# A change to a kernel

A Trainium2 kernel in raw Bass. Each change is traced through the code before it is run; then its result is given, and at the end why.

## The inputs

The reference program's inputs, by name, type and shape:

~~~text
x: float32 [6250, 256]
src: int32 [206250]
dst: int32 [206250]
L0_gnn_W: float32 [256, 256]
L0_gnn_att_src: float32 [4, 64]
L0_gnn_att_dst: float32 [4, 64]
L0_gnn_bias: float32 [256]
L0_ffn_ln_w: float32 [256]
L0_ffn_ln_b: float32 [256]
L0_ffn_W: float32 [256, 256]
L0_ffn_b: float32 [256]
~~~

## The kernel

This version passes the check below. Parts that the changes do not touch are left out, as marked.

~~~python
import itertools
import concourse.bass as bass
from concourse import mybir
from contextlib import ExitStack
F32 = mybir.dt.float32
I32 = mybir.dt.int32
I16 = mybir.dt.int16
U32 = mybir.dt.uint32
U16 = mybir.dt.uint16
BF16 = mybir.dt.bfloat16
ALU = mybir.AluOpType
ACT = mybir.ActivationFunctionType
AX = mybir.AxisListType
N, C, H, HID = 6250, 256, 4, 64
E_IN = 206250
P = 128
NT = -(-N // P)
# ... lines 18 to 21 left out
HR = HID + 1
SUMS = H * HR
ROW = SUMS + H
# ... lines 25 to 43 left out
QT = 7
NQ = NT // QT
assert NQ * QT == NT
# ... lines 47 to 55 left out
FT = [0, 4, 8, 14, 21, 28, 35, 42, NT]
NF = len(FT) - 1
FRONT = 3
JOIN = FT[FRONT] // CH
assert FT[FRONT] == CH * JOIN
OWN_ACT = [2, 0, 3]
assert all(b - a == QT for a, b in zip(FT[FRONT:], FT[FRONT + 1:]))
HS = 100.0
class Plan:
    def __init__(self, fetch, pace, below, share, norm, own, scale, step, mean, root, ready, every):
        n = QT
        self.at = dict(fetch=(fetch, pace, n), below=(below, 1, 1), share=(share, 1, 1), norm=(norm, 1, 1), own=(own, step, n),
                       scale=(scale, step, n), join=(scale + 1, step, n), both=(scale + 2, step, n),
                       spread=(scale + 3, step, n), mean=(mean, 1, 1), root=(root, 1, 1), ready=(ready, every, n))
# ... lines 70 to 72 left out
PLANS = {FRONT: Plan(-QT, 1, 3, 9, 7, 13, 9, 3, 32, 37, 39, 1)}
for b in range(FRONT + 1, NF):
    q = 24 + 80 * (b - FRONT - 1)
# ... lines 76 to 83 left out
def ready_at(j):
    t = min(CH * j + CH, NT) - 1
    if t < FT[FRONT - 1]:
        return 0
    if t < FT[FRONT]:
        return THIRD
    b = (t - FT[FRONT]) // QT + FRONT
    first, every, _ = PLANS[b].at["ready"]
    return first + every * (t - FT[b]) + 1
ALL = ITERS * NC
FAR0, EARLY = 42, 48
ROUND, APART, WIDE, THIRD = FT[FRONT - 1] // CH, JOIN, 10, 4
FAVOUR = 8
def passes():
    left, last, made = [ITERS] * NC, [-ALL] * NC, []
    for q in range(ALL):
        apart = ROUND if q < THIRD else APART if q < EARLY else WIDE
        free = [j for j in range(NC) if left[j] and ready_at(j) <= q and q - last[j] >= apart]
# ... lines 102 to 162 left out
    def add(self, ins):
        self.n += 1
        return ins.then_inc(self.sem, 1)
    def mark(self):
        return self.base + self.n
    def wait(self, mark=None):
# ... lines 169 to 204 left out
def part_tiles(b):
    return b * QT, (b + 1) * QT
# ... lines 207 to 210 left out
def node_rows(ap, t0, t1):
    pieces = []
    for p0, p1 in ((0, FULL // 16 * 16), (FULL // 16 * 16, FULL)):
        pieces.append((p0, p1, t0, t1, ap[p0 * NT:p1 * NT, :].rearrange("(p i) c -> p i c", i=NT)[:, t0:t1, :]))
    n = min(max(REST - t0, 0), t1 - t0)
    if n:
        pieces.append((FULL, P, t0, t0 + n, ap[FULL * NT + t0:FULL * NT + t0 + n, :].rearrange("(a i) c -> a i c", a=1)))
    return pieces
def build(nc, x, src, dst, gW, att_src, att_dst, gbias, ln_w, ln_b, fW, fb, out):
# ... lines 220 to 227 left out
    with ExitStack() as ctx:
        sb = lambda name, shape, dt=F32: ctx.enter_context(nc.sbuf_tensor(name, shape, dt))
        sem = lambda name: ctx.enter_context(nc.semaphore(name))
        res = dict(
            ident=sb("ident", [P, P]),
            ones=sb("ones", [P, P]),
            X=sb("X", [P, NT, C]),
            half_neg=sb("half_neg", [P, NT]),
            bst=sb("bst", [P, NT, 6]),
            mv=sb("mv", [P, NT, 2]),
            ve=sb("ve", [P, NT]),
            rstd=sb("rstd", [P, NT]),
# ... lines 240 to 246 left out
            WT=sb("WT", [P, 2, C]),
            b100=sb("b100", [P, C]),
# ... lines 249 to 272 left out
def attention(nc, sem, res, dram, x, src, dst, gW, att_src, att_dst, gbias, ln_w, ln_b, fW, fb):
    ident, ones, X, mv, rstd, ve = (res[n] for n in ("ident", "ones", "X", "mv", "rstd", "ve"))
# ... lines 275 to 281 left out
    with ExitStack() as ctx:
        sb = lambda name, shape, dt=F32: ctx.enter_context(nc.sbuf_tensor(name, shape, dt))
# ... lines 284 to 290 left out
        HROW = 2 * QT * ROW
        assert HROW + RL * SB // 2 <= 2 * T * ROW
        hrow = early[:, 0:HROW].rearrange("p (a t f) -> p a t f", a=2, t=QT)
# ... lines 294 to 302 left out
        part = sb("part", [P, 1])
# ... lines 304 to 323 left out
        RS = sb("RS", [P, 2, H, HR, T])
        flat, flat1 = (RS[:, n, :, :, :].rearrange("p h f t -> p (h f t)") for n in range(2))
        assert CW + JB * 512 // 2 + 4 * P + C <= SUMS * T
# ... lines 327 to 329 left out
        gbb = flat1[:, SUMS * T - C:SUMS * T]
        ends = [0, *itertools.accumulate((2 * C, 2 * WID, 2 * WID, 2 * C, 4 * C))]
        assert ends[-1] <= SUMS * T
# ... lines 333 to 335 left out
        lnwb = sb("lnwb", [P, C])
        lnbb = sb("lnbb", [P, C])
        brow = sb("brow", [P, ROW])
        fWs = sb("fWs", [P, 2, C])
        fWr = sb("fWr", [P, 2, C])
# ... lines 341 to 347 left out
        last_row, fixed, earlier = (spare[:, 4 * H * P + n * ROW:4 * H * P + (n + 1) * ROW] for n in range(3))
# ... lines 349 to 352 left out
        keep = sb("keep", [P, 2, HR, T])
# ... lines 354 to 360 left out
        psum = ctx.enter_context(nc.psum_tensor("psum", [P, 8 * 512], F32))
        bank = [psum[:, i * 512:(i + 1) * 512] for i in range(8)]
# ... lines 363 to 365 left out
        ps_fill = [psum[:, n * 2048:n * 2048 + CW] for n in range(2)]
        assert SUMS * T <= 7 * 512
        ps_m, ps_w = psum[:, 0:SUMS * T].rearrange("p (h f t) -> p h f t", h=H, t=T), bank[7][:, 0:H * L]
# ... lines 369 to 440 left out
        def sync_prepare(sp):
# ... lines 442 to 447 left out
            for b in range(NQ):
                if b == REST // QT:
                    sp.wait_ge(s_xpad, 1)
                for p0, p1, t0, t1, rows in node_rows(x, *part_tiles(b)):
                    sp.dma_start(X[p0:p1, t0:t1, :], rows).then_inc(s_x[b], 16)
# ... lines 453 to 462 left out
            for b in range(NQ):
                sp.wait_ge(s_hrow, (b + 1) * QT)
                sp.dma_start(haug.rearrange("(p i) c -> p i c", i=NT)[:, b * QT:(b + 1) * QT, :],
# ... lines 466 to 481 left out
        def scalar_prepare(act):
# ... lines 483 to 491 left out
            def count_blocks(i):
                if i >= JB:
                    act.wait_ge(s_sign, i - JB + 1)
                nc.scalar.activation(junk1[:, i % JB, :], ps_last[:, :], ACT.Sign, bias=nid_half[:, i:i + 1], scale=-1.0,
                                     accum_out=sign1[:, i:i + 1]).then_inc(s_sign, 1)
            def copy_x(t):
# ... lines 498 to 500 left out
                nc.scalar.activation(xT[:, t % 2, :, :], ps_xt[t % 2][:, 0:C].rearrange("p (k n) -> p k n", k=2),
                                     ACT.Copy).then_inc(s_xtc, 1)
            def logits(t):
                act.wait_ge(s_h, t + 1)
                act.wait_ge(s_rstd, t + 1)
                nc.scalar.activation(adsum[:, t, :], ps_h[t % HB][:, ROW:WID], ACT.Copy, scale=rstd[:, t:t + 1]).then_inc(s_adsum, 1)
# ... lines 507 to 510 left out
            for i0, i1 in zip(BATCH, BATCH[1:]):
                for i in range(i0, i1):
                    count_blocks(i)
                act.wait_ge(s_sign, i1)
                nc.scalar.activation(cidx[:, i0:i1], sign1[:, i0:i1], ACT.Copy, scale=0.5, bias=NSB / 2).then_inc(s_cidx, 1)
# ... lines 516 to 520 left out
        def scalar_attend(act):
            def resets(k):
                u = k % R
                return nc.scalar.activation(by_head(reset[:, u, 0:H * L])[:, :, 1:L],
                                            ZC[:, k * T:(k + 1) * T].unsqueeze(1).to_broadcast([P, H, T]), ACT.Copy)
            def keeps(k):
                wait_count(act, s_sums, H * (k - 1))
                nc.scalar.activation(keep[:, k % 2, :, 1:T], KEEP[:, k * T + 1:(k + 1) * T].unsqueeze(1).to_broadcast([P, HR, T - 1]),
                                     ACT.Copy)
            def weights(k):
                u = k % R
                act.wait_ge(s_el, k + 1)
                nc.scalar.activation(decay[:, u, :].unsqueeze(2), by_head(el[:, k % 2, :])[:, :, 0:1], ACT.Exp, bias=ZC[:, k * T:k * T + 1])
                nc.scalar.activation(ps_w, el[:, k % 2, :], ACT.Exp).then_inc(s_w, 1)
                nc.scalar.activation(G[:, u, :, SUMS:ROW], by_head(bm[:, u, :])[:, :, 1:L].rearrange("p h t -> p t h"),
                                     ACT.Copy)
            def sums_out(k):
                for h in range(H):
                    act.wait_ge(s_sums, H * k + h + 1)
                    last = nc.scalar.activation(G[:, k % R, :, h * HR:(h + 1) * HR].rearrange("p t f -> p f t"),
# ... lines 541 to 562 left out
        def gpsimd_prepare(pool):
# ... lines 564 to 577 left out
            g.memset(nullrow[:, SUMS:ROW], NEG).then_inc(s_pads, 1)
# ... lines 579 to 589 left out
            def root(b):
                t0, t1 = b * QT, (b + 1) * QT
                pool.wait_ge(s_stats, b + 1)
                ch.wait()
                g.tensor_tensor(rstd[:, t0:t1], ve[:, t0:t1], half_neg[:, t0:t1], ALU.pow).then_inc(s_rstd, QT)
            for i in range(NS):
                find_row(i)
                if i >= QT + 2 and (i - 2) % QT == 0:
                    root((i - 2) // QT - 1)
# ... lines 599 to 626 left out
        def vector_prepare(dve):
# ... lines 628 to 634 left out
            v.memset(brow[:, 0:SUMS], 1.0)
            ch.add(v.memset(brow[:, SUMS:ROW], 0.0))
# ... lines 637 to 640 left out
            ch.add(v.tensor_copy(part[:, :], part_i[:, :]))
            ch.wait()
            v.tensor_scalar(ident[:, :], iota_k[:, :], part[:, :], None, ALU.is_equal)
            ch.add(v.tensor_scalar(tri[:, :], iota_k[:, :], part[:, :], None, ALU.is_lt))
# ... lines 645 to 648 left out
            for j in range(4):
                last = v.tensor_scalar(lastd[:, j, :], ident[:, :], lasts[:, j:j + 1], None, ALU.mult)
# ... lines 651 to 654 left out
            for k in range(2):
                for a in range(2):
                    last = v.tensor_tensor(wprod[:, k, a, :], W[:, k, :], attb[:, a, :], ALU.mult)
            ch.add(last)
            ch.wait()
            for k in range(2):
                for a in range(2):
                    last = v.tensor_reduce(W2[:, k, SUMS + a * H:SUMS + (a + 1) * H],
# ... lines 663 to 665 left out
            for k in range(2):
                v.tensor_copy(W2[:, k, 0:SUMS].rearrange("p (h f) -> p h f", h=H)[:, :, 0:HID],
                              W[:, k, :].rearrange("p (h f) -> p h f", h=H))
            v.tensor_copy(brow[:, 0:SUMS].rearrange("p (h f) -> p h f", h=H)[:, :, 0:HID],
                          gbb[:, :].rearrange("p (h f) -> p h f", h=H))
            ch.wait()
            v.tensor_tensor(W2[:, :, ROW + H:WID], W2[:, :, SUMS:ROW], W2[:, :, ROW:ROW + H],
# ... lines 673 to 679 left out
            def stats(t):
                b = t // QT
                if t % QT == 0:
                    dve.wait_ge(s_x[b], 48 if t < REST else 32)
                ins = v.bn_stats(bst[:, t, :], X[:, t, :])
                if t % QT == QT - 1:
                    ch.add(ins)
                    ch.wait()
                    t0, t1 = b * QT, (b + 1) * QT
                    for t in range(t0, t1):
                        last = v.bn_aggr(mv[:, t, :], bst[:, t, :])
                    ch.add(last)
                    ch.wait()
                    v.tensor_scalar(ve[:, t0:t1], mv[:, t0:t1, 1], EPS, None, ALU.add).then_inc(s_stats, 1)
            def rows(t):
                b = t // QT
                dve.wait_ge(s_adsum, t + 1)
                if b >= 2 and t % QT == 0:
                    dve.wait_ge(s_hst[b % 2], 16 * (b // 2))
                v.scalar_tensor_tensor(out=hrow[:, b % 2, t % QT, :], in0=ps_h[t % HB][:, 0:ROW], scalar=rstd[:, t:t + 1],
                                       in1=brow[:, :], op0=ALU.mult, op1=ALU.add).then_inc(s_hrow, 1)
            dve.wait_ge(s_colsum, 1)
            for k in range(2):
                last = v.scalar_tensor_tensor(out=W2c[:, k, :], in0=ps_b[:, 0:WID], scalar=-1.0 / C, in1=W2[:, k, :],
                                              op0=ALU.mult, op1=ALU.add)
            last.then_inc(s_center, 1)
            for t in range(QT):
                stats(t)
            LAG = 40
            for t in range(NT + LAG):
                if t < NS:
                    count_edges(t)
                if t + QT < NT:
                    stats(t + QT)
                if t == NS - 1:
                    dve.wait_ge(s_cnt2, NS)
                    ch.add(v.scalar_tensor_tensor(out=begin[:, :], in0=sign1[:, :], scalar=SB / 2.0, in1=cnt2[:, :],
                                                  op0=ALU.mult, op1=ALU.add))
# ... lines 718 to 725 left out
                    ch.add(v.tensor_tensor(where[:, :, :], where[:, :, :], some[:, :].unsqueeze(1).to_broadcast([P, 2, NT]), ALU.mult))
# ... lines 727 to 738 left out
            v.tensor_scalar(ZC[:, :], KEEP[:, :], -1.0, -NEG, ALU.add, ALU.mult).then_inc(s_init, 1)
            ch.add(v.scalar_tensor_tensor(out=e1[:, :], in0=part[:, :], scalar=float(CW), in1=e1[:, :],
                                          op0=ALU.mult, op1=ALU.add))
# ... lines 742 to 745 left out
            ch.add(v.tensor_tensor(meq[:, :], meq[:, :], tri[:, :], ALU.mult))
            ch.wait()
            v.tensor_scalar(maskneg[:, :], meq[:, :], -1.0, -NEG, ALU.add, ALU.mult)
            v.scalar_tensor_tensor(out=eself[:, :, :], in0=adsum[:, :, H:2 * H], scalar=SLOPE, in1=adsum[:, :, H:2 * H],
                                   op0=ALU.mult, op1=ALU.max)
            dve.wait_ge(s_wf, 16 * 4)
            for k in range(2):
                v.tensor_tensor(fWr[:, k, :], fWs[:, k, :], lnwb[:, :], ALU.mult)
                last = v.tensor_tensor(wprod[:, k, 0, :], fWs[:, k, :], lnbb[:, :], ALU.mult)
# ... lines 755 to 759 left out
            v.tensor_scalar(rowmean[:, :], rowmean[:, :], 1.0 / C, None, ALU.mult)
            ch.add(v.tensor_tensor(bcol[:, :], bcol[:, :], fbc[:, :], ALU.add))
            ch.wait()
            for k in range(2):
                v.tensor_scalar(fWr[:, k, :], fWr[:, k, :], rowmean[:, k:k + 1], HS, ALU.subtract, ALU.mult)
                last = v.tensor_scalar(bdiag[:, k, :], ident[:, :], bcol[:, k:k + 1], HS, ALU.mult, ALU.mult)
            last.then_inc(s_center, 1)
            dve.wait_ge(s_wt, 1)
            for a in range(2):
                v.tensor_copy(WT[:, a, :], ps_xt[a][:, 0:C])
            ch.add(v.tensor_copy(b100[:, :], ps_b[:, 0:C]))
# ... lines 771 to 773 left out
            for h in range(H):
                dve.wait_ge(s_head, h + 1)
                v.tensor_tensor_scan(AD[:, h, :], KEEP[:, :], ps_fill[h % 2], 0.0, ALU.mult, ALU.add).then_inc(s_fill, 1)
        def vector_attend(dve):
# ... lines 778 to 780 left out
            def logit_sum(k):
# ... lines 782 to 785 left out
                ch.add(v.tensor_tensor(z[:, k % 2, :, :], G[:, u, :, SUMS:ROW].rearrange("p t h -> p h t"),
                                       AD[:, :, k * T:(k + 1) * T], ALU.add))
                done["z"] = ch.mark()
            def logit_leaky(k):
                u = k % R
                ch.wait(done["z"])
                ch.add(v.scalar_tensor_tensor(out=by_head(lz[:, u, :])[:, :, 1:L], in0=z[:, k % 2, :, :], scalar=SLOPE,
                                              in1=z[:, k % 2, :, :], op0=ALU.mult, op1=ALU.max))
# ... lines 794 to 813 left out
            def messages(k):
                u = k % R
                dve.wait_ge(s_w, k + 1)
                for h in range(H):
                    wait_count(dve, s_sums, H * (k - 1) + h + 1)
                    w = by_head(ps_w)[:, h, 1:L].unsqueeze(2).to_broadcast([P, T, HR])
                    last = v.tensor_tensor(ps_m[:, h, :, :].rearrange("p f t -> p t f"), G[:, u, :, h * HR:(h + 1) * HR], w, ALU.mult)
                ch.add(last)
                done["msg"] = ch.mark()
            def carry_in(k):
                ch.wait(done["msg"])
                dve.wait_ge(s_sums, H * k)
                for h in range(H):
                    first = ps_m[:, h, :, 0:1]
                    last = v.scalar_tensor_tensor(out=first, in0=RS[:, (k - 1) % 2, h, :, T - 1:T], scalar=decay[:, k % R, h:h + 1],
                                                  in1=first, op0=ALU.mult, op1=ALU.add)
                ch.add(last)
                done["msg"] = ch.mark()
            def sums_of(k, h):
# ... lines 833 to 835 left out
                v.tensor_tensor_scan(RS[:, k % 2, h, :, :].rearrange("p f t -> p (f t)"), keep[:, k % 2, :, :].rearrange("p f t -> p (f t)"),
                                     ps_m[:, h, :, :].rearrange("p f t -> p (f t)"), 0.0, ALU.mult, ALU.add).then_inc(s_sums, 1)
# ... lines 838 to 851 left out
        def tensor_prepare(pe):
# ... lines 853 to 860 left out
            def transposes(t):
                if t % QT == 0:
                    pe.wait_ge(s_x[t // QT], 48 if t < REST else 32)
# ... lines 864 to 906 left out
        def tensor_fix(pe):
# ... lines 908 to 914 left out
            for h in range(H):
                last = nc.tensor.matmul(ps_tsum[:, h * HR:(h + 1) * HR], twT[:, h, :], tail[:, h * HR:(h + 1) * HR],
                                        start=True, stop=True)
            last.then_inc(s_tsum, 1)
        def vector_fix(dve):
            ch = Chain(dve, s_dfix)
            v = nc.vector
            heads = lambda ap: ap[:, 0:SUMS].rearrange("p (h f) -> p h f", h=H)
            dve.wait_ge(s_tail, 1)
            for h in range(H):
                last = v.tensor_scalar(tdiag[:, h, :], ident[:, :], tail[:, SUMS + h:SUMS + h + 1], None, ALU.mult)
            last.then_inc(s_tdiag, 1)
            dve.wait_ge(s_trow, 1)
            ch.add(v.tensor_tensor(tm, ps_trow.rearrange("p (h q) -> p h q", h=H),
                                   maskneg[:, :].unsqueeze(1).to_broadcast([P, H, P]), ALU.add))
# ... lines 930 to 932 left out
            v.tensor_tensor(tm, tm, tmax.unsqueeze(2).to_broadcast([P, H, P]), ALU.subtract).then_inc(s_tlog, 1)
            dve.wait_ge(s_e1, 16)
            ch.add(v.tensor_tensor(emax, tmax, last_row[:, SUMS:ROW], ALU.max))
            ch.wait()
            v.tensor_tensor(ediff[:, 0, :], last_row[:, SUMS:ROW], emax, ALU.subtract)
            v.tensor_tensor(ediff[:, 1, :], tmax, emax, ALU.subtract).then_inc(s_ediff, 1)
            v.tensor_copy(fixed[:, SUMS:ROW], emax)
            dve.wait_ge(s_escale, 1)
            v.tensor_tensor(heads(fixed), heads(last_row), escale[:, 0, :].unsqueeze(2).to_broadcast([P, H, HR]), ALU.mult)
            dve.wait_ge(s_tsum, 1)
            ch.add(v.tensor_tensor(heads(earlier), heads(ps_tsum), escale[:, 1, :].unsqueeze(2).to_broadcast([P, H, HR]), ALU.mult))
            ch.wait()
            v.tensor_tensor(fixed[:, 0:SUMS], fixed[:, 0:SUMS], earlier[:, 0:SUMS], ALU.add).then_inc(s_fixed, 1)
        def sync(sp):
            sync_prepare(sp)
            with nc.allow_non_contiguous_dma(reason="a step's indices of each partition"):
                for turn in range(2):
                    load_idx(sp, turn)
                for q in range(FLY):
                    sp.wait_ge(s_scat[q], 16 * ((NT - q + FLY - 1) // FLY))
                sp.dma_start(raw[:, :, :], adz[0:EPAD, :].rearrange("(p c) h -> p c h", c=CW)).then_inc(s_raw, 16)
                sync_attend(sp)
        def gpsimd(pool):
            gpsimd_prepare(pool)
            gpsimd_attend(pool)
            gpsimd_fix(pool)
        def scalar(act):
            scalar_prepare(act)
            act.wait_ge(s_init, 2)
            scalar_attend(act)
            scalar_fix(act)
        def vector(dve):
            vector_prepare(dve)
            vector_attend(dve)
            vector_fix(dve)
        def tensor(pe):
            tensor_prepare(pe)
            tensor_fix(pe)
        return sync, gpsimd, scalar, vector, tensor, s_merged
def scan_ffn(nc, sem, res, dram, out, s_merged):
    ident, mv, rstd, nmr, ve, bst, half_neg = (res[n] for n in ("ident", "mv", "rstd", "nmr", "ve", "bst", "half_neg"))
    X, WT, b100, eself, end_idx = (res[n] for n in ("X", "WT", "b100", "eself", "end_idx"))
    haug, sums = dram["haug"], dram["sums"]
    with ExitStack() as ctx:
        sb = lambda name, shape, dt=F32: ctx.enter_context(nc.sbuf_tensor(name, shape, dt))
        Hs = sb("Hs", [P, NT, C])
        own = sb("own", [P, 2, QT, ROW])
        S = sb("S", [P, 2, QT, ROW])
        th, h1, hs = (sb(n, [P, RT, CH * C]) for n in ("th", "h1", "hs"))
        h2, h2T = (sb(n, [P, RX, CH * C]) for n in ("h2", "h2T"))
        turned = nc.dram_tensor("turned", (RX, P, 2 * CH * C), U16).ap()
        apart = sb("apart", [P, 2, 2, QT, H])
        share = sb("share", [P, 2, 2, QT, H])
        spare = sb("spare", [P, 1])
        den = sb("den", [P, 2, QT, H])
        part = sb("partw", [P, 2, 2, QT, H])
        cst = sb("cst", [P, RV, CH, 9])
        cmv = sb("cmv", [P, RV, CH, 2])
        rs = sb("rs", [P, RV, CH])
        nmean = sb("nmean", [P, NT])
        psum = ctx.enter_context(nc.psum_tensor("ps", [P, 8 * 512], F32))
        assert FT[1] * C == 2 * 512 == (FT[2] - FT[1]) * C and (FT[3] - FT[2]) * C == 3 * 512
        ps_sum = [psum[:, n * 512:m * 512] for n, m in ((4, 6), (6, 8), (0, 3))]
        ps_g = [psum[:, n * 512:(n + 1) * 512] for n in (3, 7, 0, 1, 2)]
# ... lines 997 to 1002 stand in the diff
        s_below = sem("s_below")
        s_share = sem("s_share")
        s_part = sem("s_part")
        s_ownw = sem("s_ownw")
        s_ownt = sem("s_ownt")
        s_weighted = sem("s_weighted")
        s_joined = sem("s_joined")
        s_taken = sem("s_taken")
        s_scaled = sem("s_scaled")
        s_agg = sem("s_agg")
        s_added = sem("s_added")
        s_x1var = sem("s_x1var")
        s_x1root = sem("s_x1root")
        s_norm = sem("s_norm")
        s_ready = sem("s_ready")
        s_aff = sem("s_aff")
        s_tanh = sem("s_tanh")
        s_add = sem("s_add")
        s_silu = sem("s_silu")
        s_ve = sem("s_ve")
        s_r = sem("s_r")
        s_xp = sem("s_xp")
        s_h2T = sem("s_h2T")
        s_prod = sem("s_prod")
        s_dffn = sem("s_dffn")
        s_bn = sem("s_bn")
        s_pffn = sem("s_pffn")
        s_split = sem("s_split")
        s_sent = [sem(f"s_sent{n}") for n in range(RT)]
        s_turned = [sem(f"s_turned{n}") for n in range(RX)]
        s_fin = sem("s_fin")
        s_out = sem("s_out")
        FIRST, MID, LAST = 0, 1, 2
        def chunk_rows(ap, j, w):
            return ap[:, j * CH:j * CH + w, :].rearrange("p a c -> p (a c)")
        def iterate(step, after):
            for q in range(ALL + after):
                step(At(q))
        def pieces(b):
            n = FT[b + 1] - FT[b]
            if b == FRONT - 1:
                return [(0, QT - n // 2, 0, n // 2), (1, QT - n // 2, n // 2, n)]
            if b == FRONT:
                return [(0, 0, 0, FT[1]), (1, 0, FT[1], n)]
            return [(b % 2, 0, 0, n)]
        def tiles_before(b):
            return QT * (b - FRONT)
        def sync(sp):
            def own_rows(b):
                t0, t1 = FT[b:b + 2]
                sp.dma_start(own[:, b % 2, 0:t1 - t0, :], haug.rearrange("(p i) c -> p i c", i=NT)[:, t0:t1, :]).then_inc(s_own[b], 16)
            def send(q):
                sp.wait_ge(s_split, FARS[q.n])
                wait_count(sp, s_turned[q.u], 16 * (TURNED[q.n] - 1))
                sp.dma_start(turned[q.u, :, :], hs[:, q.t, :].bitcast(U16)).then_inc(s_sent[q.t], 16)
            def turn(q):
                sp.wait_ge(s_sent[q.t], 16 * SENT[q.n])
                wait_count(sp, s_prod, q.n + 1 - RX)
                sp.dma_start_transpose(h2T[:, q.u, :].bitcast(U16).rearrange("p (b n) -> p b n", n=2 * P),
                                       turned[q.u, :, :].rearrange("p (l c) -> (p l) c", l=2)).then_inc(s_turned[q.u], 16)
            parts = [0]
            def store(j):
                sp.wait_ge(s_fin, FINISHED[j])
                for p0, p1, t0, t1, rows in node_rows(out, j * CH, min((j + 1) * CH, NT)):
                    sp.dma_start(rows, X[p0:p1, t0:t1, :]).then_inc(s_out, 16)
                    parts[0] += 1
            sp.wait_ge(s_merged, 16)
            for b in range(FRONT + 2):
                if b == 2:
                    sp.wait_ge(s_scaled, 1)
                if b > 2:
                    sp.wait_ge(s_agg, b - 2)
                own_rows(b)
            def own_row(b, i):
                t = FT[b] + i
                sp.wait_ge(s_joined, tiles_before(b - 2) + i + 1)
                sp.dma_start(own[:, b % 2, i, :], haug.rearrange("(p i) c -> p i c", i=NT)[:, t, :]).then_inc(s_own[b], 16)
            loads = {}
            for b in range(FRONT + 2, NF):
                first, every, count = PLANS[b - 2].at["join"]
                for i in range(count):
                    loads[first + every * i + 4] = b, i
            def step(p):
# ... lines 1086 to 1096 left out
        def gpsimd(pool):
# ... lines 1098 to 1100 left out
            def end_row(b, i):
                t = FT[b] + i
                wait_count(pool, s_S[t % FLY], 16 * (t // FLY))
                if b == FRONT and i in (0, FT[1]):
                    pool.wait_ge(s_scaled, 1 if i == 0 else 2)
                if b == FRONT + 1 and i == 0:
                    pool.wait_ge(s_scaled, FRONT)
                if b == FRONT + 1 and i < FT[1]:
                    pool.wait_ge(s_weighted, i + 1)
                if i == 0 and b >= FRONT + 2:
                    pool.wait_ge(s_weighted, tiles_before(b - 1))
                n, slot, first, _ = next(piece for piece in pieces(b) if piece[2] <= i < piece[3])
                pool.indirect_dma_start(out=S[:, n, slot + i - first, :], out_offset=None, in_=sums[:, :],
                                        in_offset=bass.IndirectOffsetOnAxis(ap=end_idx[:, t:t + 1], axis=0),
                                        ).then_inc(s_S[t % FLY], 16)
            def roots(b):
                t0, t1 = FT[b:b + 2]
                pool.wait_ge(s_x1var, b + 1)
                power = g.tensor_tensor(rstd[:, t0:t1], ve[:, t0:t1], half_neg[:, t0:t1], ALU.pow)
                if b >= FRONT:
# ... lines 1121 to 1124 left out
                g.tensor_tensor(nmr[:, t0:t1], rstd[:, t0:t1], nmean[:, t0:t1], ALU.mult).then_inc(s_x1root, 1)
            def own_tile(b, i):
                if i == 0:
                    pool.wait_ge(s_own[b], 16 if b < FRONT + 2 else 16 * QT)
                    pool.wait_ge(s_part, b + 1)
                o = own[:, b % 2, i, 0:SUMS].rearrange("p (h f) -> p h f", h=H)[:, :, 0:HID]
                g.tensor_tensor(o, o, part[:, b % 2, 1, i, :].unsqueeze(2).to_broadcast([P, H, HID]), ALU.mult).then_inc(s_ownt, 1)
            def add(q):
                pool.wait_ge(s_tanh, q.n + 1)
                wait_count(pool, s_silu, q.n + 1 - RT)
                pool.nop(nofuse=True)
                n = q.w * C
                g.tensor_tensor(h1[:, q.t, 0:n], chunk_rows(Hs, q.j, q.w), th[:, q.t, 0:n], ALU.add).then_inc(s_add, 1)
            def root(q, count):
                last = q.n + count - 1
                pool.wait_ge(s_ve, last + 1)
                wait_count(pool, s_aff, last + 1 - RV)
                of = slice(q.v, q.v + count)
                g.tensor_tensor(rs[:, of, :], cmv[:, of, :, 1], half_neg[:, 0:count * CH].rearrange("p (a c) -> p a c", c=CH),
                                ALU.pow).then_inc(s_r, 1)
            for b in range(FRONT):
                for i in range(4):
                    end_row(b, i)
            roots(0)
            end_row(FRONT - 1, 4)
            end_row(FRONT - 1, 5)
            add(At(0))
            add(At(1))
            for i in range(5):
                end_row(FRONT, i)
            roots(1)
            root(At(0), 1)
            root(At(1), 1)
            add(At(2))
            add(At(3))
            end_row(FRONT, 5)
            end_row(FRONT, 6)
            roots(2)
            root(At(2), 1)
            root(At(3), 1)
            add(At(4))
            def step(p):
                if p.n < 5:
                    return
                if due(p, "fetch"):
                    end_row(*due(p, "fetch"))
                if due(p, "root"):
                    roots(due(p, "root")[0])
                if p.runs:
                    add(p)
                if due(p, "own"):
                    own_tile(*due(p, "own"))
                for q in p.late(ROOTING):
                    if 4 <= q.n < FAR0:
                        root(q, 1)
                    if q.n >= FAR0 and q.n % G3 == G3 - 1:
                        root(q.on(1 - G3), G3)
            iterate(step, 4)
        def scalar(act):
            def shares(b):
                act.wait_ge(s_below, b + 1)
                n = FT[b + 1] - FT[b]
                nc.scalar.activation(share[:, b % 2, :, 0:n, :], apart[:, b % 2, :, 0:n, :], ACT.Tanh, scale=0.5).then_inc(s_share, 1)
            def own_tile(b, i):
                if i == 0:
                    act.wait_ge(s_own[b], 16)
                    act.wait_ge(s_part, b + 1)
                for h in range(H):
                    o = own[:, b % 2, i, h * HR:h * HR + HID]
                    last = nc.scalar.activation(o, o, ACT.Copy, scale=part[:, b % 2, 1, i, h:h + 1])
                return last
            def normalise(b, i):
                t = FT[b] + i
                if i == 0:
                    act.wait_ge(s_x1root, b + 1)
                last = nc.scalar.activation(Hs[:, t, :], X[:, t, :], ACT.Identity,
                                            scale=rstd[:, t:t + 1], bias=nmr[:, t:t + 1])
                if t % CH or t == NT - 1:
                    last.then_inc(s_norm, 1)
            def front_own(b):
                for i in range(OWN_ACT[b]):
                    last = own_tile(b, i)
                last.then_inc(s_ownw, 1)
            def front_rows(b, chunk):
                for i in range(CH * chunk, CH * (chunk + 1)):
                    normalise(b, i)
            def silu(q):
                n = q.w * C
                act.wait_ge(s_add, q.n + 1)
                wait_count(act, s_ve, q.n + 1 - RX)
                if q.n >= RX:
                    before = q.n - RX
                    if FAR[before]:
                        act.wait_ge(s_split, FARS[before])
                    else:
                        act.wait_ge(s_xp, NEARS[before])
                nc.scalar.activation(h2[:, q.u, 0:n], h1[:, q.t, 0:n], ACT.Silu, scale=1.0 / HS).then_inc(s_silu, 1)
            def copy_t(q):
                n = q.w * C
                act.wait_ge(s_xp, NEARS[q.n])
                wait_count(act, s_prod, q.n + 1 - RX)
                nc.scalar.activation(h2T[:, q.u, 0:n], ps_x[q.x][:, 0:n], ACT.Copy).then_inc(s_h2T, 1)
            def split(q):
                act.wait_ge(s_silu, q.n + 1)
                wait_count(act, s_sent[q.t], 16 * (SENT[q.n] - 1))
                nc.scalar.activation(hs[:, q.t, :].bitcast(U16).rearrange("p (l c) -> p l c", l=2),
                                     h2[:, q.u, :].bitcast(U16).rearrange("p (c l) -> p l c", l=2), ACT.Copy).then_inc(s_split, 1)
            def tanh(q):
                n = q.w * C
                if FORMER[q.n] is None:
                    if q.j < JOIN:
                        act.wait_ge(s_norm, q.j + 1)
# ... lines 1237 to 1242 left out
                nc.scalar.activation(th[:, q.t, 0:n], chunk_rows(Hs, q.j, q.w), ACT.Tanh, scale=1.0 / HS).then_inc(s_tanh, 1)
# ... lines 1244 to 1258 left out
            front_rows(1, 0)
            tanh(At(2))
            front_rows(1, 1)
            tanh(At(3))
            silu(At(2))
            silu(At(3))
            copy_t(At(2))
            copy_t(At(3))
            front_rows(2, 0)
            tanh(At(4))
            def step(p):
                if p.n <= 4:
                    return
                if due(p, "share"):
                    shares(due(p, "share")[0])
                if THIRD <= p.n < THIRD + JOIN - ROUND:
                    front_rows(FRONT - 1, p.n - THIRD)
                if p.runs:
                    tanh(p)
                for q in p.late(SPLIT):
                    if q.far:
                        split(q)
                for q in p.late(SILU):
                    if q.n >= 4:
                        silu(q)
                for q in p.late(COPYING):
                    if q.n >= 4 and not q.far:
                        copy_t(q)
            iterate(step, 4)
        def vector(dve):
            dve.wait_ge(s_merged, 16)
            ch = Chain(dve, s_dffn)
            v = nc.vector
            ch.add(v.memset(cst[:, :, :, 6:8], 0.0))
            ch.add(v.memset(cst[:, :, :, 8:9], C * EPS))
            ch.wait()
            def shares(b):
                t0, t1 = FT[b:b + 2]
                i, n = b % 2, t1 - t0
                for q in range(FLY):
                    dve.wait_ge(s_S[q], 16 * ((t1 - q + FLY - 1) // FLY))
                for m, slot, i0, i1 in pieces(b):
                    gathered, alone = S[:, m, slot:slot + i1 - i0, SUMS:ROW], eself[:, t0 + i0:t0 + i1, :]
                    v.tensor_tensor(apart[:, i, 0, i0:i1, :], gathered, alone, ALU.subtract)
                    last = v.tensor_tensor(apart[:, i, 1, i0:i1, :], alone, gathered, ALU.subtract)
                last.then_inc(s_below, 1)
            def norms(b):
# ... lines 1306 to 1325 stand in the diff
            def weighted(to, rows, b, a, i0, i1):
                return v.tensor_tensor(tile_heads(to, HID if a == 0 else HR), tile_heads(rows, HR),
                                       part[:, b % 2, a, i0:i1, :].unsqueeze(3).to_broadcast([P, i1 - i0, H, HID]), ALU.mult)
            def gathered(b):
                for m, slot, i0, i1 in pieces(b):
                    last = weighted(Hs[:, FT[b] + i0:FT[b] + i1, :], S[:, m, slot:slot + i1 - i0, :], b, 0, i0, i1)
                return last
            def gathered_tile(b, i):
                n, slot, first, _ = next(piece for piece in pieces(b) if piece[2] <= i < piece[3])
                return v.tensor_tensor(ps_m.rearrange("p (h f) -> p h f", h=H), S[:, n, slot + i - first, 0:SUMS].rearrange("p (h f) -> p h f", h=H)[:, :, 0:HID],
                                       ps_part[:, b % 2, i, :].unsqueeze(2).to_broadcast([P, H, HID]), ALU.mult)
            def joined(b, i):
                to = ps_m.rearrange("p (h f) -> p h f", h=H)
                return v.tensor_tensor(to, to, own[:, b % 2, i, 0:SUMS].rearrange("p (h f) -> p h f", h=H)[:, :, 0:HID], ALU.add)
            def own_rows(b, i0, i1):
                o = own[:, b % 2, i0:i1, :]
                return weighted(o, o, b, 1, i0, i1)
            def added(b, i0, i1, agg):
                xs = X[:, FT[b] + i0:FT[b] + i1, :].rearrange("p t c -> p (t c)")
                return v.scalar_tensor_tensor(out=xs, in0=agg, scalar=0.0, in1=xs, op0=ALU.max, op1=ALU.add)
            def tile_joined(b, i):
                for h in range(H):
                    c = slice(h * HR, h * HR + HID)
                    last = v.scalar_tensor_tensor(out=Hs[:, FT[b] + i, h * HID:(h + 1) * HID], in0=S[:, b % 2, i, c],
                                                  scalar=part[:, b % 2, 0, i, h:h + 1], in1=own[:, b % 2, i, c],
                                                  op0=ALU.mult, op1=ALU.add)
                return last
            def spread(b, i):
                return v.bn_stats(bst[:, FT[b] + i, :], X[:, FT[b] + i, :])
            def means(b):
                t0, t1 = FT[b:b + 2]
                for t in range(t0, t1):
# ... lines 1358 to 1364 stand in the diff
                dve.wait_ge(s_part, b + 1)
                dve.wait_ge(s_own[b], 16)
                ch.add(own_rows(b, OWN_ACT[b], n))
                ch.wait()
                for i in range(OWN_ACT[b], n):
                    last = tile_joined(b, i)
                dve.wait_ge(s_ownw, b + 1)
                for i in range(OWN_ACT[b]):
                    last = tile_joined(b, i)
                last.then_inc(s_scaled, 1)
            def all_added(b):
                n = FT[b + 1] - FT[b]
                if b == 0:
                    dve.wait_ge(s_scaled, 1)
                    agg = Hs[:, FT[b]:FT[b + 1], :].rearrange("p t c -> p (t c)")
                else:
                    dve.wait_ge(s_agg, b)
                    agg = ps_sum[b]
                added(b, 0, n, agg).then_inc(s_added, 1)
                dve.wait_ge(s_added, b + 1)
                for i in range(n):
                    last = spread(b, i)
                ch.add(last)
                ch.wait()
                means(b)
            def all_weighted(b):
                n = FT[b + 1] - FT[b]
                dve.wait_ge(s_part, b + 1)
                ch.add(gathered(b))
                dve.wait_ge(s_own[b], 16)
                own_rows(b, OWN_ACT[b], n).then_inc(s_scaled, 1)
            at = {}
            def later_part(q):
                if due(q, "below"):
                    shares(due(q, "below")[0])
                if due(q, "norm"):
                    norms(due(q, "norm")[0])
                if due(q, "scale"):
                    b, i = due(q, "scale")
                    if i == 0:
                        dve.wait_ge(s_part, b + 1)
                    gathered_tile(b, i).then_inc(s_weighted, 1)
                if due(q, "join"):
                    b, i = due(q, "join")
                    n = tiles_before(b) + i
                    dve.wait_ge(s_weighted, n + 1)
                    dve.wait_ge(s_ownt, n + 1)
                    joined(b, i).then_inc(s_joined, 1)
                if due(q, "both"):
                    b, i = due(q, "both")
                    n = tiles_before(b) + i
                    dve.wait_ge(s_joined, n + 1)
                    added(b, i, i + 1, ps_m).then_inc(s_taken, 1)
                if due(q, "spread"):
                    b, i = due(q, "spread")
                    dve.wait_ge(s_taken, tiles_before(b) + i + 1)
                    ch.add(spread(b, i))
                    at[b, "spread"] = ch.mark()
                if due(q, "mean"):
                    b = due(q, "mean")[0]
                    ch.wait(at[b, "spread"])
                    means(b)
            def stats(q):
                dve.wait_ge(s_silu, q.n + 1)
                wait_count(dve, s_ve, q.n + 1 - RV)
                for a in range(q.w):
                    last = v.bn_stats(cst[:, q.v, a, 0:6], h2[:, q.u, a * C:(a + 1) * C])
                last.then_inc(s_bn, 1)
            def moments(q):
                dve.wait_ge(s_bn, q.n + 1)
                if q.n >= RV:
                    dve.wait_ge(s_r, ROOTS[q.n - RV])
                dve.nop(nofuse=True)
                for a in range(q.w):
                    last = v.bn_aggr(cmv[:, q.v, a, :], cst[:, q.v, a, :])
                last.then_inc(s_ve, 1)
            def affine(q, a):
                if a == 0:
                    dve.wait_ge(s_prod, q.n + 1)
                    dve.wait_ge(s_r, ROOTS[q.n])
                if a >= q.w:
                    return
                ins = v.scalar_tensor_tensor(out=Hs[:, q.j * CH + a, :], in0=ps_g[q.u][:, a * C:(a + 1) * C],
                                             scalar=rs[:, q.v, a:a + 1], in1=b100[:, :], op0=ALU.mult, op1=ALU.add)
                if a == q.w - 1:
                    ins.then_inc(s_aff, 1)
# ... lines 1451 to 1457 stand in the diff
                if i == 0:
                    ch.wait(at[b, "shift"])
                last = v.scalar_tensor_tensor(out=Hs[:, t, :], in0=X[:, t, :], scalar=rstd[:, t:t + 1],
                                              in1=ps_nmr[:, i:i + 1].to_broadcast([P, C]), op0=ALU.mult, op1=ALU.add)
                if t % CH or t == NT - 1:
                    last.then_inc(s_ready, 1)
            def final(j):
                w = SHORT if j == NC - 1 else CH
                dve.wait_ge(s_aff, SEEN[j] + 1)
                v.scalar_tensor_tensor(out=chunk_rows(X, j, w), in0=chunk_rows(Hs, j, w), scalar=1.0 / HS,
                                       in1=chunk_rows(X, j, w), op0=ALU.mult, op1=ALU.add).then_inc(s_fin, 1)
            def spread_of(q):
                stats(q)
                moments(q)
            shares(0)
            norms(0)
            all_joined(0)
            shares(1)
            all_added(0)
            norms(1)
            all_weighted(1)
            shares(2)
            norms(2)
            all_weighted(2)
            all_added(1)
            spread_of(At(0))
            spread_of(At(1))
            all_added(2)
            spread_of(At(2))
            spread_of(At(3))
            def step(p):
                row = due(p.on(6), "ready")
                if row and row[1] == 0:
                    shifts(row[0])
                later_part(p)
                leads = [q for q in p.late(LEAD) if q.n >= 4]
                lags = [p] if p.n < FAR0 else [q for q in p.late(AFFINE) if q.n >= FAR0]
                for q in leads:
                    stats(q)
                if row:
                    normalise(*row)
                for q in lags:
                    affine(q, 0)
                for q in leads:
                    moments(q)
                for q in lags:
# ... lines 1504 to 1507 left out
        def tensor(pe):
            def heads(ap, width):
                return ap[:, 0:H * width].rearrange("p (h f) -> p h f", h=H)[:, :, 0:HID]
            def add_own(b):
# ... lines 1512 to 1514 left out
                for j in range(FT[b + 1] - FT[b]):
                    to = heads(ps_sum[b][:, j * C:(j + 1) * C], HID)
                    nc.tensor.matmul(to, ident[:, :], heads(Hs[:, FT[b] + j, :], HID), start=True, stop=False)
                    last = nc.tensor.matmul(to, ident[:, :], heads(own[:, b % 2, j, :], HR), start=False, stop=True)
# ... lines 1519 to 1525 left out
            def product(q):
# ... lines 1527 to 1533 left out
                for a in range(q.w):
                    for k in range(2):
                        last = nc.tensor.matmul(ps_g[q.u][:, a * C:(a + 1) * C], h2T[:, q.u, (a * 2 + k) * P:(a * 2 + k + 1) * P],
# ... lines 1537 to 1558 left out
def kernel(x, src, dst, L0_gnn_W, L0_gnn_att_src, L0_gnn_att_dst, L0_gnn_bias,
# ... lines 1560 to 1572 left out
    out = nc.dram_tensor("out", (N, C), F32, kind="ExternalOutput").ap()
    build(nc, *args, out)
    return run_bass_kernel_spmd(nc, [arrays], core_ids=[0]).results[0]["out"]
~~~

## The check

Each version is built for the chip and then run in the instruction-level simulator with its race detector on. The run must end, and the outputs must be finite and agree with the reference within bounds. A version can fail by a data race, a semaphore race, a deadlock, NaN or inf, wrong values, a read of memory that it has not written, or a refusal by the build. The simulator fills memory that was never written with NaN and refuses most reads of bytes that still belong to an earlier tile.

## Change 1, to the kernel above

~~~diff
--- before.py
+++ after.py
@@ -997,6 +997,9 @@
         ps_x = [psum[:, n * 512:(n + 1) * 512] for n in (4, 5)]
         ps_m = psum[:, 6 * 512:6 * 512 + C]
         ps_part = psum[:, 6 * 512 + C:6 * 512 + C + 2 * QT * H].rearrange("p (b i h) -> p b i h", b=2, h=H)
+        at_share = 6 * 512 + C + 2 * QT * H + QT
+        ps_share = psum[:, at_share:at_share + 2 * QT * H].rearrange("p (a i h) -> p a i h", a=2, h=H)
+        ps_nmean = psum[:, at_share + 2 * QT * H:at_share + 2 * QT * H + QT]
         ps_nmr = psum[:, 6 * 512 + C + 2 * QT * H:6 * 512 + C + 2 * QT * H + QT]
         s_own = [sem(f"s_own{b}") for b in range(NF)]
         s_S = [sem(f"s_S{q}") for q in range(FLY)]
@@ -1306,20 +1309,21 @@
                 i, n = b % 2, FT[b + 1] - FT[b]
                 d = den[:, i, 0:n, :]
                 dve.wait_ge(s_share, b + 1)
-                ch.add(v.tensor_scalar(share[:, i, :, 0:n, :], share[:, i, :, 0:n, :], 1.0, None, ALU.add))
+                both = share[:, i, :, 0:n, :] if b < FRONT else ps_share
+                ch.add(v.tensor_scalar(both, share[:, i, :, 0:n, :], 1.0, None, ALU.add))
                 ch.wait()
                 for m, slot, i0, i1 in pieces(b):
-                    ch.add(v.tensor_tensor(den[:, i, i0:i1, :], S[:, m, slot:slot + i1 - i0, HID:SUMS:HR], share[:, i, 0, i0:i1, :], ALU.mult))
+                    ch.add(v.tensor_tensor(den[:, i, i0:i1, :], S[:, m, slot:slot + i1 - i0, HID:SUMS:HR], both[:, 0, i0:i1, :], ALU.mult))
                 ch.wait()
-                ch.add(v.tensor_tensor(d, d, share[:, i, 1, 0:n, :], ALU.add))
+                ch.add(v.tensor_tensor(d, d, both[:, 1, :, :], ALU.add))
                 ch.wait()
                 ch.add(v.reciprocal(d, d))
                 ch.wait()
                 if b >= FRONT:
-                    v.tensor_tensor(ps_part[:, i, :, :], share[:, i, 0, :, :], d, ALU.mult)
-                    v.tensor_tensor(part[:, i, 1, :, :], share[:, i, 1, :, :], d, ALU.mult).then_inc(s_part, 1)
+                    v.tensor_tensor(ps_part[:, i, :, :], both[:, 0, :, :], d, ALU.mult)
+                    v.tensor_tensor(part[:, i, 1, :, :], both[:, 1, :, :], d, ALU.mult).then_inc(s_part, 1)
                     return
-                v.tensor_tensor(part[:, i, :, 0:n, :], share[:, i, :, 0:n, :], d.unsqueeze(1).to_broadcast([P, 2, n, H]),
+                v.tensor_tensor(part[:, i, :, 0:n, :], both, d.unsqueeze(1).to_broadcast([P, 2, n, H]),
                                 ALU.mult).then_inc(s_part, 1)
             def tile_heads(ap, width):
                 return ap[:, :, 0:H * width].rearrange("p t (h f) -> p t h f", h=H)[:, :, :, 0:HID]
@@ -1358,7 +1362,7 @@
                     last = v.bn_aggr(mv[:, t, :], bst[:, t, :])
                 ch.add(last)
                 ch.wait()
-                v.tensor_scalar(nmean[:, t0:t1], mv[:, t0:t1, 0], -1.0, None, ALU.mult)
+                v.tensor_scalar(ps_nmean if b >= FRONT else nmean[:, t0:t1], mv[:, t0:t1, 0], -1.0, None, ALU.mult)
                 v.tensor_scalar(ve[:, t0:t1], mv[:, t0:t1, 1], EPS, 1.0 / (HS * HS), ALU.add, ALU.mult).then_inc(s_x1var, 1)
             def all_joined(b):
                 n = FT[b + 1] - FT[b]
@@ -1451,7 +1455,7 @@
             def shifts(b):
                 t0, t1 = FT[b:b + 2]
                 dve.wait_ge(s_x1root, b + 1)
-                ch.add(v.tensor_tensor(ps_nmr, rstd[:, t0:t1], nmean[:, t0:t1], ALU.mult))
+                ch.add(v.tensor_tensor(ps_nmr, rstd[:, t0:t1], ps_nmean, ALU.mult))
                 at[b, "shift"] = ch.mark()
             def normalise(b, i):
                 t = FT[b] + i
~~~

### Trace

1. Hunks in order.
   - Hunk 1 adds the offset `at_share`, and `ps_share` and `ps_nmean`, both views of `psum` in bank 6.
   - Hunk 2 makes `norms(b)` put share plus 1 into `both`. That is the SBUF `share` slice for b < FRONT and `ps_share` otherwise. The den, add and part lines read `both`.
   - Hunk 3 makes `means(b)` write `ps_nmean` for b >= FRONT and `nmean` otherwise.
   - Hunk 4 makes `shifts(b)` read `ps_nmean`.
   - No semaphore is added or removed.

2. Do the new views overlap older ones or leave the bank? With C=256, QT=7 and H=4:
   - `ps_m` is columns 3072..3328.
   - `ps_part` is 3328 plus 56, ending at 3384.
   - `ps_nmr` is 3384..3391.
   - `at_share` = 3072+256+56+7 = 3391.
   - `ps_share` is 3391..3447.
   - `ps_nmean` is 3447..3454.
   Bank 6 ends at 3584, so all fit in one bank with no overlap. The dtype is fp32, so each start is a multiple of 4 bytes, and the narrow-write rule for PSUM does not arise.

3. Who else uses bank 6? `ps_sum[1]` is `psum[:, 6*512:8*512]`, `ps_g` uses banks 3, 7, 0, 1, 2 and `ps_x` uses 4 and 5. The PE writes `ps_sum[1]` in the front part. The Vector queue runs `all_added(1)`, which has `dve.wait_ge(s_agg, b)` and reads `ps_sum[1]`, before its step loop. The first `ps_share` write is in `norms(3)`, reached through `later_part` at "norm" step 7, after that. The visible PE code writes bank 6 only for b=1. The Trainium skill's PSUM page says two engines in one bank and quadrant collide even at different columns. Here only VectorE remains in bank 6, so the wait on `s_agg` closes it.

4. Shapes in `norms`, front case b=0: n=4 and `both` is `share[:, 0, :, 0:4, :]`, [P,2,4,4]. `both[:, 0, i0:i1, :]` equals the old slice, and `both[:, 1, :, :]` has 4 rows against `d` of 4 rows. For b=2, n=6 and pieces are (0,4,0,3) and (1,4,3,6), so the slices are 0:3 and 3:6. For b=3, pieces are (0,0,0,4) and (1,0,4,7). The `ps_share` rows 0:4 and 4:7 match, and `den[:, 1, 0:7, :]` meets [P,7,4]. The assert on FT makes every later block 7 tiles, so the last block also has full shape.

5. Operand legality. A VectorE instruction may take at most one tensor input from PSUM.
   - `tensor_scalar(both, share...)` has an SBUF input.
   - The den product takes S from SBUF and `both` from PSUM.
   - `tensor_tensor(d, d, both[:, 1])` has one PSUM input.
   - The `ps_part` and `part` products take `both` from PSUM and `d` from SBUF.
   - `ps_nmr = rstd * ps_nmean` has rstd in SBUF.
   None has two. The four-dimensional broadcast product is reached only for b < FRONT, where `both` is SBUF, because `return` precedes it.

6. Does a read come before its write has completed? The Vector page warns that same-engine read-after-write needs a semaphore. In `norms`, the write is `ch.add(...)`, followed by `ch.wait()` before the den loop, and each later read stands behind further waits. The final two instructions read `both` and `d` after the wait on the reciprocal. RAW on `ps_share` is closed.

7. `ps_share` is single where `share` had two halves. Can block b+1 overwrite live data? `norms(b)` writes and consumes it inside one call, and no other printed reader exists. The tensor_scalar of `norms(4)` comes after the part product of `norms(3)` in the strict FIFO Vector queue. Between them stand several `ch.wait` calls in `means` and spread work, and waits on `s_weighted` from later instructions. `later_part` of "scale" i=0 also waits `s_part` at b+1, fired by that very product. The overwrite is ordered.

8. The SBUF `share` half is now only read by the Vector engine for b >= 3. ACT rewrites half b%2 in `shares(b+2)` after `s_below` reaches b+3, which Vector raises after `norms(b)`. For b=1 to b=3 the in-place write of `norms(1)` precedes the `s_below` increment of `shares(3)` in the same way. There is one fewer write than before and no lost wait.

9. `ps_nmean` chain. `means(3)` issues the `ps_nmean` write, then the `ve` write with `.then_inc(s_x1var, 1)`. GpSimd `roots(3)` waits `s_x1var` at 4, and `shifts(3)` waits `s_x1root` at 4. The increment of `s_x1var` comes from a later instruction of the same engine than the `ps_nmean` write. Is that enough for the earlier write? Vector is strict FIFO, and the page says one intervening Vector op or a semaphore removes the stale read. Both are present here, plus a GpSimd round trip. RAW is closed.

10. Overwrite of the single `ps_nmean`. `means(3)` is at Vector step 32 and its ready at 39, so with `due(p.on(6), "ready")` taken as a six-step lead, `shifts(3)` falls at step 33. Block 4's base is q=24, and each later base is 80 further on. `means(4)` needs seven tiles of scale, join, both and spread through the one `ps_m`, so it falls well after 33. The exact Plan arguments for b >= 4 are in left-out lines. `ps_nmr` is single as well and is held through seven normalises, so its own lifetime is the longer one. Mean(b+1) ahead of shifts(b) would be a clash, which an 80-step spacing makes remote; a later overwrite stands behind the `ch.wait(at[b, "shift"])` of `normalise(b, 0)`, which orders it after the read in `shifts(b)`.

11. Does any reader still expect `nmean` in SBUF for b >= 3? GpSimd's printed `nmr` product reads `nmean[:, t0:t1]`. It must not be reached for b >= FRONT, or it would read columns of `nmean` that this version does not write. The `if b >= FRONT:` body is left out (1121 to 1124). `nmr` is read in ACT `normalise`, called by printed code only for blocks 1 and 2. The Vector `normalise` uses `ps_nmr`. So even an unwanted product would hardly reach the output, and `shifts` doing the product itself fits an early return. For b < 3, `nmean` is still written before `s_x1var`.

12. Is the old PSUM content a hazard? `ps_share` is fully written (56 columns) by the tensor_scalar, and `ps_nmean` fully (7 columns) by `means`, before each read. No matmul accumulates there afterwards, so the written bits are irrelevant. Numerically the values are unchanged fp32.

13. Weighing. No fault was found. The riskiest new access is the `shifts` read of `ps_nmean`, closed by `dve.wait_ge(s_x1root, b + 1)`. The bank 6 takeover is closed by `dve.wait_ge(s_agg, b)` in `all_added(1)`. What remains is the left-out Plan spacing and GpSimd branch. The forecast is a pass.

Verdict before the run: it passes the check (chance of passing: 91 in 100).

### Result

The version passed the check.

## Why change 1 passed

A near version failed with a data race:

~~~text
PsumBankConflict: PSUM bank conflict (core 0): DVE READ(ps) and the earlier Activation WRITE(ps) both use PSUM bank 6, partitions 0-31, and nothing orders them: the earlier instruction is Activation instruction #1826 and engine DVE is only synchronized with Activation instructions through #1821.
Prior Instruction I-18725 : ACT Activation wait:S[s_below]>=6 out=[dt.float32@ps_set+3447:[[4096, 128], [1, 56]]] in=[dt.float32@apart_set+56:[[112, 128], [1, 56]], 0, 0.5, 0] func=ActivationFunctionType.Tanh  update:S[s_share]++1
[cut]
~~~

From that version to this one:

~~~diff
--- before.py
+++ after.py
@@ -983,4 +983,5 @@
         turned = nc.dram_tensor("turned", (RX, P, 2 * CH * C), U16).ap()
         apart = sb("apart", [P, 2, 2, QT, H])
+        share = sb("share", [P, 2, 2, QT, H])
         spare = sb("spare", [P, 1])
         den = sb("den", [P, 2, QT, H])
@@ -998,6 +999,6 @@
         ps_part = psum[:, 6 * 512 + C:6 * 512 + C + 2 * QT * H].rearrange("p (b i h) -> p b i h", b=2, h=H)
         at_share = 6 * 512 + C + 2 * QT * H + QT
-        ps_share = [psum[:, n:n + 4 * QT * H].rearrange("p (b a i h) -> p b a i h", b=2, a=2, h=H) for n in (3 * 512, at_share)]
-        ps_nmean = psum[:, at_share + 4 * QT * H:at_share + 4 * QT * H + QT]
+        ps_share = psum[:, at_share:at_share + 2 * QT * H].rearrange("p (a i h) -> p a i h", a=2, h=H)
+        ps_nmean = psum[:, at_share + 2 * QT * H:at_share + 2 * QT * H + QT]
         ps_nmr = psum[:, 6 * 512 + C + 2 * QT * H:6 * 512 + C + 2 * QT * H + QT]
         s_own = [sem(f"s_own{b}") for b in range(NF)]
@@ -1036,6 +1037,4 @@
         s_out = sem("s_out")
         FIRST, MID, LAST = 0, 1, 2
-        def share_of(b):
-            return ps_share[b >= FRONT][:, b % 2, :, 0:FT[b + 1] - FT[b], :]
         def chunk_rows(ap, j, w):
             return ap[:, j * CH:j * CH + w, :].rearrange("p a c -> p (a c)")
@@ -1189,5 +1188,5 @@
                 act.wait_ge(s_below, b + 1)
                 n = FT[b + 1] - FT[b]
-                nc.scalar.activation(share_of(b), apart[:, b % 2, :, 0:n, :], ACT.Tanh, scale=0.5).then_inc(s_share, 1)
+                nc.scalar.activation(share[:, b % 2, :, 0:n, :], apart[:, b % 2, :, 0:n, :], ACT.Tanh, scale=0.5).then_inc(s_share, 1)
             def own_tile(b, i):
                 if i == 0:
@@ -1311,19 +1310,19 @@
                 d = den[:, i, 0:n, :]
                 dve.wait_ge(s_share, b + 1)
-                share = share_of(b)
-                ch.add(v.tensor_scalar(share, share, 1.0, None, ALU.add))
+                both = share[:, i, :, 0:n, :] if b < FRONT else ps_share
+                ch.add(v.tensor_scalar(both, share[:, i, :, 0:n, :], 1.0, None, ALU.add))
                 ch.wait()
                 for m, slot, i0, i1 in pieces(b):
-                    ch.add(v.tensor_tensor(den[:, i, i0:i1, :], S[:, m, slot:slot + i1 - i0, HID:SUMS:HR], share[:, 0, i0:i1, :], ALU.mult))
+                    ch.add(v.tensor_tensor(den[:, i, i0:i1, :], S[:, m, slot:slot + i1 - i0, HID:SUMS:HR], both[:, 0, i0:i1, :], ALU.mult))
                 ch.wait()
-                ch.add(v.tensor_tensor(d, d, share[:, 1, :, :], ALU.add))
+                ch.add(v.tensor_tensor(d, d, both[:, 1, :, :], ALU.add))
                 ch.wait()
                 ch.add(v.reciprocal(d, d))
                 ch.wait()
                 if b >= FRONT:
-                    v.tensor_tensor(ps_part[:, i, :, :], share[:, 0, :, :], d, ALU.mult)
-                    v.tensor_tensor(part[:, i, 1, :, :], share[:, 1, :, :], d, ALU.mult).then_inc(s_part, 1)
+                    v.tensor_tensor(ps_part[:, i, :, :], both[:, 0, :, :], d, ALU.mult)
+                    v.tensor_tensor(part[:, i, 1, :, :], both[:, 1, :, :], d, ALU.mult).then_inc(s_part, 1)
                     return
-                v.tensor_tensor(part[:, i, :, 0:n, :], share, d.unsqueeze(1).to_broadcast([P, 2, n, H]),
+                v.tensor_tensor(part[:, i, :, 0:n, :], both, d.unsqueeze(1).to_broadcast([P, 2, n, H]),
                                 ALU.mult).then_inc(s_part, 1)
             def tile_heads(ap, width):
~~~

The easiest place to break is bank 6, which holds `ps_m`, `ps_part`, `ps_nmr` and now `ps_share` and `ps_nmean`. VectorE works there on `gathered_tile`, `joined` and `added` while ScalarE prepares a later block. The new version keeps ScalarE out: its Tanh still writes SBUF, `nc.scalar.activation(share[:, b % 2, :, 0:n, :], ...)`. VectorE carries the value into PSUM itself with `v.tensor_scalar(both, share[:, i, :, 0:n, :], 1.0, None, ALU.add)`, after `dve.wait_ge(s_share, b + 1)`.

The near version wrote `share_of(b)` from ScalarE. Its message names a Tanh with `wait:S[s_below]>=6`, so b is 5, writing at 3447. That is `at_share` 3391 plus 56, the odd half. The write waits only for `s_below`, and VectorE goes on to other bank 6 reads before it waits on `s_share`. The DVE read is not named; likely it is one of `ps_m`, `ps_part` or `ps_nmr`. DVE was synchronized only through Activation #1821, and the write is #1826.

The deciding rule is in the message and in the Trainium skill's PSUM page: two engines in one bank and quadrant must be ordered, even at disjoint columns. After the front, the printed code leaves only VectorE in bank 6.

On a chip. No chip run of this version is shown, and a pass in the simulator leaves that open.

The trace in hindsight. The forecast was right. Step 3 decided it: "Here only VectorE remains in bank 6" is the property that the near version broke. Step 8 adds that ScalarE rewrites the SBUF half.

Step 10 is false where it says "an 80-step spacing makes remote". The printed `q = 24 + 80 * (b - FRONT - 1)` gives 24 for block 4, and block 3's plan is printed separately with mean at 32 and ready at 39, which by the six-step lead puts shifts at 33. So 80 holds only from block 4 on.

Steps 7 and 10 rested on the left-out plans of later blocks, and step 11 on the left-out `if b >= FRONT:` body. The pass settles for the simulator that no NaN or race comes from them.

To carry over. When a buffer moves from SBUF into a PSUM bank already in use, list every engine that writes or reads the buffer. Check that each access is ordered against all of the other engines' accesses to that bank, not only against those to the same columns.
